# A change to a kernel

A Trainium2 kernel in raw Bass. Each change is traced through the code before it is run; then its result is given, and at the end why.

## The inputs

From the reference program:

~~~python
kernel_name = 'mk_prb_d1_jaxref_r4_513f70'
~~~

The reference program's inputs, by name, type and shape:

~~~text
L0_attn_x: float32 [1, 2048, 512]
L0_attn_slope_rate: float32 [16, 1, 1]
L0_attn_W_qkvu: float32 [2048, 512]
L0_attn_W_out: float32 [512, 512]
L0_ffn_w_router: float32 [512]
L0_ffn_wq: float32 [512, 2048]
L0_ffn_bq: float32 [2048]
L0_ffn_wk: float32 [512, 1024]
L0_ffn_bk: float32 [1024]
L0_ffn_wv: float32 [512, 1024]
L0_ffn_bv: float32 [1024]
L0_ffn_wo: float32 [2048, 512]
L0_ffn_w_gate: float32 [512, 2048]
L0_ffn_w_up: float32 [512, 2048]
L0_ffn_w_down: float32 [2048, 512]
L0_ffn_ln1_w: float32 [512]
L0_ffn_ln2_w: float32 [512]
~~~

## The kernel

This version passes the check below. Parts that the changes do not touch are left out, as marked.

~~~python
import math
import concourse.bass as bass
from concourse import mybir
from contextlib import ExitStack
P = 128
N_TOK, DM = 2048, 512
NH, DH = 16, 32
NK = DM // P
GROUP = 256
G = N_TOK // GROUP
CH = GROUP // P
N_TILES = N_TOK // P
SEL = N_TOK // 8
NS = SEL // P
FH, FKV, FD = 16, 8, 128
# ... lines 16 to 22 stand in the diff
    f32, f32r, bf16, i32 = mybir.dt.float32, mybir.dt.float32r, mybir.dt.bfloat16, mybir.dt.int32
    ALU, ACT = mybir.AluOpType, mybir.ActivationFunctionType
    V, S, T, Q = nc.vector, nc.scalar, nc.tensor, nc.gpsimd
    x_t = x.rearrange("(n p) d -> n p d", p=P)
# ... lines 27 to 33 left out
    with ctx:
        start_of_sbuf, end_of_sbuf = nc.sbuf_base + 31 & ~31, nc.sbuf_usable_end
        def at(name, kb, shape, dt=f32):
            offset = start_of_sbuf + int(kb * KB)
            size = math.prod(shape[1:]) * (2 if dt == bf16 else 4)
            assert offset + size <= end_of_sbuf, name
            return nc.alloc_sbuf_tensor_at(name, shape, dt, offset=offset)
        W_SPLIT = {q: tuple(at(f"W{q}{part}", 16 * n + 8 * i, [P, NK, DM], f32r) for i, part in enumerate("hl"))
                   for n, q in enumerate("KQVU")}
        raw = [at(f"raw{i}", kb, [P, 4, DM]) for i, kb in enumerate((124, 0, 8))]
        whi = [at(f"whi{i}", 16 + 16 * i, [P, 4, DM], f32r) for i in range(3)]
        wlo = [at(f"wlo{i}", 24 + 16 * i, [P, 4, DM], f32r) for i in range(3)]
        xTh, xTl = (at(n, kb, [P, 2, NK, GROUP], f32r) for n, kb in (("xTh", 64), ("xTl", 72)))
        KR = at("KR", 64, [P, FKV, SEL])
        x1, delta = (at(n, kb, [P, NS, DM]) for n, kb in (("x1", 64), ("delta", 68)))
        KT, QT, VT, UT = ([at(f"{n}{p}", 80 + 16 * p + 4 * i, [P, CH, DM] if n == "VT" else [P, NK, GROUP]) for p in range(2)]
                          for i, n in enumerate(("KT", "QT", "VT", "UT")))
        raw_w = {q: at(f"raw_{q}", kb, [P, NK, DM]) for q, kb in (("K", 80), ("V", 88), ("Q", 96), ("U", 104))}
        staged = at("staged", 80, [P, 2, 2 * SEL])
        rope1, rope2 = (at(n, kb, [P, 2, SEL]) for n, kb in (("rope1", 88), ("rope2", 90)))
        QR = [at(f"QR{i}", kb, [P, 4, SEL]) for i, kb in enumerate((112, 158, 96, 104))]
# ... lines 55 to 61 stand in the diff
        ties = at("ties", 128, [P, N_TOK], bf16)
        XA = at("XA", 132, [P, 2, NK, P])
        MR = at("MR", 154, [P, 2, 2 * P])
        hs = at("hs", 132, [P, NS, DM])
        marks = [at(f"marks{i}", 136 + 4 * i, [P, N_TOK], bf16) for i in range(2)]
        lag, ahead = (at(n, kb, [P, P]) for n, kb in (("lag", 136), ("ahead", 136.5)))
        score_rows = at("score_rows", 136, [N_TILES, P])
        dump = at("dump", 140, [P, DM])
        xsn = at("xsn", 136, [P, NS, DM])
        tab = at("tab", 140, [P, NS * 2 * FD])
        XR = [at(f"XR{i}", kb, [P, DM]) for i, kb in enumerate((140, 142, 190))]
        HTh, HTl = (at(n, kb, [P, NK, SEL], f32r) for n, kb in (("HTh", 144), ("HTl", 148)))
        CS = at("CS", 152, [P, 2, SEL])
        raw_out = at("raw_out", 144, [P, NK, DM])
        uoh, uol = ([at(f"{n}{i}", kb, [P, NK, P], f32r) for i, kb in enumerate(homes)]
                    for n, homes in (("uoh", (154, 132, 186)), ("uol", (156, 134, 188))))
        DEC, A = (at(n, kb, [P, NH, P]) for n, kb in (("DEC", 158), ("A", 166)))
        QD, KD = at("QD", 174, [P, NK, P]), at("KD", 176, [P, DM])
        qdec, sq = (at(n, kb, [P, NK, P]) for n, kb in (("qdec", 178), ("sq", 180)))
        state, state_dec = (at(n, kb, [P, NK, DH]) for n, kb in (("state", 184), ("state_dec", 186)))
        kdec = at("kdec", 182, [P, DM])
        uo = at("uo", 190, [P, 2, NK, P])
        park_l, park_h = (at(n, kb, [P, 2, NK, P], f32r) for n, kb in (("park_l", 190), ("park_h", 116)))
        sq_sum = at("sq_sum", 194.5, [P, P])
        SM, PR, PN = (at(n, kb, [P, 2, 3 * P]) for n, kb in (("SM", 166), ("PR", 169), ("PN", 172)))
        PT = at("PT", 175, [P, 2, 3 * P])
        OTh, OTl = (at(n, kb, [P, 2, SEL], f32r) for n, kb in (("OTh", 181), ("OTl", 183)))
        ao, sg = at("ao", 166, [P, NS, DM]), at("sg", 170, [P, 2, 2 * SEL])
        Woh, Wol = (at(n, kb, [P, NK, DM], f32r) for n, kb in (("Woh", 196), ("Wol", 204)))
        wr_b = at("wr_b", 214, [P, DM])
        ident = at("ident", 216, [P, P])
        below, above, ones_sq = (at(n, 216.5 + 0.25 * i, [P, P], bf16)
                                      for i, n in enumerate(("below", "above", "ones_sq")))
# ... lines 95 to 97 left out
        stats = at("stats", 220.875, [P, NX, 6])
# ... lines 99 to 101 left out
        bqkv = at("bqkv", 221.09375, [P, 2 * FKV + FH])
# ... lines 103 to 110 left out
        mv, var_eps, gain, shift, ms_all, r_all = col(2 * N_TILES), *(col(N_TILES) for _ in range(5))
        mv = mv.rearrange("p (n t) -> p n t", t=2)
        rstd = mv[:, :, 1]
# ... lines 114 to 116 left out
        score_all, n_ge, n_gt, n_eq, rank, chosen, place, before = (col(N_TILES) for _ in range(8))
# ... lines 118 to 120 left out
        def wide(w):
            return lambda i: w.rearrange("(k p) n -> p k n", p=P)[:, :, i * DM:(i + 1) * DM]
# ... lines 123 to 126 left out
        order = ["K0", "V0", "Q0", "V1", "Q1", "K1", "Q2", "O0", "Q3", "O1", "O2", "O3",
                 "G0", "U0", "G1", "U1", "D0", "G2", "U2", "D1", "G3", "U3", "D2", "D3"]
        block_of = {k: n for n, k in enumerate(order)}
# ... lines 130 to 134 left out
        unit_of_step = {1: 8, 2: 9, 3: 10, 4: 11, 5: 12, 6: 13, 8: 14, 9: 15}
        PT_AT, PV_AT, WO_AT = 2, 3, 4
        STEPS = FH + WO_AT
        late_outs = (13, 14, 15)
        out_steps = [0, 1, 2, 3, 4, 5, 7, 8, 10, 11, 12, 13, 14]
        out_at = {h: n for n, h in enumerate(out_steps)}
        bank_jobs = [("unit", u) for u in range(in_chunks)]
        for h in range(STEPS):
            bank_jobs += [("unit", unit_of_step[h])] if h in unit_of_step else []
# ... lines 144 to 147 left out
        def unit_needed(h):
            kv = h // (FH // FKV)
# ... lines 150 to 156 left out
        def value_bias(h):
            return bqkv[:, FKV + FH + h // (FH // FKV):FKV + FH + h // (FH // FKV) + 1]
# ... lines 159 to 163 left out
        load_at = {0: "Q3", 1: "O1", 3: "O2", 5: "O3", 7: "G0", 9: "U0", 10: "G1", 13: "U1", 19: "D0"}
        def ln_tiles(N):
            return [M for M in (2 * N + 7, 2 * N + 8) if NXN <= M < N_TILES]
        RANK, CHOOSE, INDEX, HIDDEN = 6, 10, 11, 12
        def ranked(N, position):
            return 4 * (N - RANK) + position if RANK <= N < RANK + N_TILES // 4 else None
        psum = ctx.enter_context(nc.psum_tensor("banks", [P, 8, 512], f32))
        B = [psum[:, n, :] for n in (0, 7, 1, 2, 4, 3, 6, 5)]
        sums = psum[:, 4:8, 0:P]
# ... lines 173 to 179 stand in the diff
            return (h % 4 + h // 4) % 4
        def by_row(h):
# ... lines 182 to 188 left out
        def chunk(tiles, N):
            return tiles[N // CH % 2][:, :, N % CH * P:(N % CH + 1) * P]
        def sems(names):
            return [ctx.enter_context(nc.semaphore(n)) for n in names.split()]
        class Chain:
            def __init__(self, eng, done):
                self.eng, self.done, self.n = eng, done, 0
            def link(self, ins):
# ... lines 197 to 203 stand in the diff
        shead_in, shid_in, wr_in, sbc_in, score_out = sems("shead_in shid_in wr_in sbc_in score_out")
        part_in, out_w_in = sems("part_in out_w_in")
        w_raw_k, w_raw_q = sems("w_k_0 w_k_1 w_k_2 w_k_3"), sems("w_q_0 w_q_1 w_q_2 w_q_3")
        w_raw = dict(zip("VU", sems("w_raw_v w_raw_u")))
        picked, scattered = sems("picked scattered")
        consts, iota_ok, masks_ok, tok_ok, lag_ok = sems("consts iota_ok masks_ok tok_ok lag_ok")
        decays_ok, dec_ok, causal_ok = sems("decays_ok dec_ok causal_ok")
        k_w_hi, k_w_lo, q_w_hi, q_w_lo, v_w_hi, v_w_lo = sems("k_w_hi k_w_lo q_w_hi q_w_lo v_w_hi v_w_lo")
        u_w_hi, u_w_lo, o_w_hi, o_w_lo = sems("u_w_hi u_w_lo o_w_hi o_w_lo")
        var_ok, rstd_ok, xn_ok, score_ok, gains_ok = sems("var_ok rstd_ok xn_ok score_ok gains_ok")
        xt_ps, xt_hi, xt_lo, proj_ps, proj_sb = sems("xt_ps xt_hi xt_lo proj_ps proj_sb")
        q_dec, kt_ps, k_dec = sems("q_dec kt_ps k_dec")
        s_ps, masked, inter_ps, kv_ps, pv_ps = sems("s_ps masked inter_ps kv_ps pv_ps")
        state_dk, state_ok, uo_ok, sq_ok, sum_sq, rms_ps, ms_ok, r_ok = sems(
            "state_dk state_ok uo_ok sq_ok sum_sq rms_ps ms_ok r_ok")
        uo_hi, uo_lo, out_ps, base_ok, final_ok = sems("uo_hi uo_lo out_ps base_ok final_ok")
        turned_ps, turned_ok, compared, tied, counted = sems("turned_ps turned_ok compared tied counted")
        rank_ok, cnt_ps, oh_ok, idx_ps, idx_ok, pick_read = sems("rank_ok cnt_ps oh_ok idx_ps idx_ok pick_read")
        dve_chain, pool_chain, state_zero = sems("dve_chain pool_chain state_zero")
        fw_hi, fw_lo = sems("fw_hi fw_lo")
        var_s_ok, r_s_ok, hs_ok, ht_ps, tab_ps = sems("var_s_ok r_s_ok hs_ok ht_ps tab_ps")
        cs_ok, ht_hi, ht_lo, sel_ok = sems("cs_ok ht_hi ht_lo sel_ok")
        unit_ps, unit_b, rope_ok, value_ok = sems("unit_ps unit_b rope_ok value_ok")
        sc_ps, sm_ok, exp_ok, pn_ok, pt_ps, pt_ok = sems("sc_ps sm_ok exp_ok pn_ok pt_ps pt_ok")
        sum_ok, ot_ps, ot_hi, ot_lo, wo_ps = sems("sum_ok ot_ps ot_hi ot_lo wo_ps")
        gate_exp, gate_ok = sems("gate_exp gate_ok")
        ao_ok, g_ps, u_ps, sg_ok, mt_ok, mt_hi, mt_lo = sems("ao_ok g_ps u_ps sg_ok mt_ok mt_hi mt_lo")
        down_ps, delta_ok = sems("down_ps delta_ok")
        def last_use(b):
            if b < 3:
                return proj_ps, NPROJ * (G - 1) + 2 * (b + 2)
            k, i = order[b - 3][0], int(order[b - 3][1])
# ... lines 236 to 239 left out
        def proj_tiles(N):
            group = N // CH + 1
            return [NPROJ * group + PER_SLOT * (N % CH) + i for i in range(PER_SLOT)] if group < G else []
        def unit_at(N, position):
            return 4 * (N - (N_TILES - CH)) + position if N >= N_TILES - CH else None
        slots_of_chunks = range(-CH, N_TILES)
        block = ctx.enter_context(nc.Block())
        @block.sync
        def _(sp):
# ... lines 249 to 255 stand in the diff
            def store_ln(M):
                sp.wait_ge(rstd_ok, M + 1)
                sp.dma_start(ln_all[M].rearrange("(p t) -> p t", t=2), mv[:, M, :]).then_inc(ln_out[M % 2], 16)
            def load_turned(M):
                if M >= NXN + 2:
                    sp.wait_ge(xt_lo, M - 1)
                sp.dma_start(XA[:, M % 2].rearrange("p k t -> p (k t)"), xT_t[M]).then_inc(xa_in[M % 2], 16)
                sp.wait_ge(ln_out[M % 2], 16 * ((M - NXN) // 2 + 1))
                sp.dma_start(MR[:, M % 2, :], ln_all[M].partition_broadcast(P)).then_inc(xa_in[M % 2], 16)
            def store_uo(N):
                sp.wait_ge(uo_lo, N + 1)
                for part, src in enumerate((park_h, park_l)):
                    sp.dma_start(uo_all[N, part], src[:, N % 2].bitcast(f32).rearrange("p k m -> p (k m)"))\
                        .then_inc(uo_out[N % 2], 16)
            def load_uo(N):
# ... lines 271 to 274 left out
                elif N == 2:
                    sp.wait_ge(state_ok, N_TILES - 1)
                else:
                    sp.wait_ge(out_ps, N - NUO + 1)
                sp.wait_ge(uo_out[N % 2], 32 * (N // 2 + 1))
                for part, dst in enumerate((uoh, uol)):
                    sp.dma_start(dst[N % NUO][:].bitcast(f32).rearrange("p k m -> p (k m)"), uo_all[N, part])\
                        .then_inc(ur_in[N % NUO], 16)
            def load_x_again(N):
                if N < 2:
                    sp.wait_ge(tab_ps, 1)
                elif N < NXR:
                    for c in range(2):
                        sp.wait_ge(uo_out[c], 32 * N_TILES // 2)
                else:
                    sp.wait_ge(stored[N % NXR], 16 * (N // NXR))
                sp.dma_start(XR[N % NXR][:], x_t[N]).then_inc(xr_in[N % NXR], 16)
            def store(N):
                sp.wait_ge(final_ok, N + 1)
                sp.dma_start(out_t[N], XR[N % NXR][:]).then_inc(stored[N % NXR], 16)
            def load_block(b):
                k = order[b]
# ... lines 297 to 303 left out
            load_x(0)
            sp.dma_start(shead, s_head.partition_broadcast(P)).then_inc(shead_in, 16)
            load_x(1)
            sp.dma_start(shid, s_hid).then_inc(shid_in, 16)
            for k in range(NK):
                sp.dma_start(raw_w["K"][:, k, :], WT_v[:, k, DM:2 * DM]).then_inc(w_raw_k[k], 16)
            load_x(2)
            for k in range(NK):
                sp.dma_start(raw_w["Q"][:, k, :], WT_v[:, k, 0:DM]).then_inc(w_raw_q[k], 16)
            load_x(3)
            sp.dma_start(raw_w["V"][:], WT_v[:, :, 2 * DM:3 * DM]).then_inc(w_raw["V"], 16)
            sp.dma_start(wr_b[:], w_router.partition_broadcast(P)).then_inc(wr_in, 16)
            sp.dma_start(raw_w["U"][:], WT_v[:, :, 3 * DM:4 * DM]).then_inc(w_raw["U"], 16)
            load_x(4)
# ... lines 318 to 330 stand in the diff
                if NXN < N + XT_AHEAD + 1 < N_TILES:
                    load_turned(N + XT_AHEAD + 1)
                if N == RANK - 1:
# ... lines 334 to 336 left out
                    for s in range(NXN):
                        sp.wait_ge(xn_out[s], 16 * (N_TILES // NXN))
                    sp.dma_start(s_bc[:], scores.partition_broadcast(P)).then_inc(sbc_in, 16)
                if N == RANK + 2:
                    for dst, src in ((bqkv[:, 0:FKV], bk), (bqkv[:, FKV:FKV + FH], bq), (bqkv[:, FKV + FH:], bv),
# ... lines 342 to 363 left out
            for h in range(STEPS):
                if h in out_at:
                    n = out_at[h]
                    load_uo(n + NUO)
# ... lines 368 to 371 left out
                if h in load_at:
                    load_block(block_of[load_at[h]])
            for b in range(block_of["D0"] + 1, len(order)):
                load_block(b)
                if b == block_of["D0"] + 1:
                    for N in late_outs:
                        store(N)
            for c in range(NXR):
                sp.wait_ge(stored[c], 16 * len(range(c, N_TILES, NXR)))
        @block.scalar
        def _(act):
# ... lines 383 to 393 left out
            def xt_high(M):
                if M < NXN:
                    act.wait_ge(xt_ps, M + 1)
                    src = tiles4(xt_bank(M)[:])
                else:
                    act.wait_ge(xt_ok, M - NXN + 1)
                    src = XA[:, M % 2]
                act.wait_ge(proj_ps, NPROJ * max(M // CH - 1, 0))
                S.activation(xTh[:, M // CH % 2, :, M % CH * P:(M % CH + 1) * P], src, ACT.Copy).then_inc(xt_hi, 1)
            def evacuate(tile):
# ... lines 404 to 406 left out
                if j == 0:
                    used = CH * max(g - 1, 0)
                    if name == "K":
                        act.wait_ge(q_w_lo if g else k_w_lo, NK), act.wait_ge(s_ps, used), act.wait_ge(kt_ps, used)
                    if name == "Q":
                        act.wait_ge(q_w_lo, NK), act.wait_ge(s_ps, used), act.wait_ge(q_dec, used)
# ... lines 413 to 426 left out
            def mean_square(N):
                act.wait_ge(rms_ps, N + 1)
                S.activation(ms_all[:, N:N + 1], rms_bank(N)[:, 0:1], ACT.Identity, bias=eps_rms).then_inc(ms_ok, 1)
# ... lines 430 to 441 left out
            def block_hi(b):
                act.wait_ge(raw_in[b % 3], 16 * (b // 3 + 1))
                act.wait_ge(*last_use(b))
                S.activation(halves(b)[0][:], raw[b % 3][:], ACT.Copy).then_inc(fw_hi, 1)
# ... lines 446 to 481 left out
            for N in slots_of_chunks:
                tiles = proj_tiles(N)
                if N == N_TILES - 3:
                    block_hi(0)
# ... lines 486 to 492 stand in the diff
                if N == N_TILES - 3:
                    block_hi(1)
                if N == N_TILES - 2:
                    block_hi(3)
                if N + XT_AHEAD < N_TILES:
                    xt_high(N + XT_AHEAD)
                count_marks(ranked(N, 1))
# ... lines 500 to 507 stand in the diff
                if N >= 0:
                    act.wait_ge(uo_ok, N + 1)
# ... lines 510 to 515 left out
                if N == N_TILES - 3:
                    block_hi(2)
                if N == N_TILES - 2:
                    block_hi(4)
            act.wait_ge(sel_ok, NS)
            S.activation(gate, sel_score, ACT.Exp, scale=-1.0).then_inc(gate_exp, 1)
            def base(N):
                act.wait_ge(xr_in[N % NXR], 16 * (N // NXR + 1)), act.wait_ge(gains_ok, 1)
                S.activation(XR[N % NXR][:], XR[N % NXR][:], ACT.Identity, scale=gain[:, N:N + 1],
# ... lines 525 to 532 left out
            for h in range(STEPS):
                p, g = h - PT_AT, h - PV_AT
                if h == 1:
                    block_hi(block_of["Q2"])
                if h < FH:
# ... lines 538 to 544 left out
                if h == 1:
                    mean_square(N_TILES - 1)
                if 0 <= p < FH:
# ... lines 548 to 551 left out
                if h < FH - 2:
# ... lines 553 to 555 left out
                if h in hi_after:
                    block_hi(block_of[hi_after[h]])
                if 0 <= g < FH:
                    act.wait_ge(ot_ps, g + 1)
# ... lines 560 to 566 stand in the diff
                ins = S.activation(ao[:, t, :], B[6 + t][:], ACT.Copy, scale=gate[:, t:t + 1])
            ins.then_inc(ao_ok, 1)
            base(late_outs[0])
            base(late_outs[1])
            hidden_high(1)
            block_hi(block_of["G1"])
            base(late_outs[2])
            for j in range(4):
# ... lines 575 to 580 left out
                block_hi(block_of[f"G{j}"] + 3) if block_of[f"G{j}"] + 3 < len(order) else None
# ... lines 582 to 586 left out
                for b in range(block_of[f"G{j}"] + 4, (block_of[f"G{j + 1}"] if j < 3 else len(order)) + 3):
                    if b < len(order):
                        block_hi(b)
        @block.vector
        def _(dve):
            ch = Chain(dve, dve_chain)
            V.memset(minus_half, -0.5)
            V.memset(mean1, 1.0 / DM)
            V.memset(eps_rms, 1e-6).then_inc(consts, 1)
# ... lines 596 to 602 stand in the diff
                s = M % NX
                dve.wait_ge(rstd_ok, M + 1)
# ... lines 605 to 611 stand in the diff
                if M:
                    dve.wait_ge(score_ok, M)
                V.tensor_tensor_reduce(out=dump[:], in0=XN[M % NXN][:], in1=wr_b[:], scale=1.0, scalar=0.0, op0=ALU.mult,
                                       op1=ALU.add, accum_out=score_all[:, M:M + 1]).then_inc(score_ok, 1)
            def gains():
                ch.link(V.tensor_tensor(shift, mv[:, :, 0], rstd, ALU.mult))
                V.tensor_scalar(gain, rstd, 1.0, None, ALU.add)
                V.tensor_scalar(shift, shift, -1.0, None, ALU.mult).then_inc(gains_ok, 1)
            def xt_low(M):
                at = slice(M % CH * P, (M % CH + 1) * P)
                dve.wait_ge(xt_hi, M + 1)
                src = tiles4(xt_bank(M)[:]) if M < NXN else XA[:, M % 2]
                V.tensor_tensor(xTl[:, M // CH % 2, :, at], src, xTh[:, M // CH % 2, :, at].bitcast(f32),
                                ALU.subtract).then_inc(xt_lo, 1)
            def turned_norm(M):
                dve.wait_ge(xa_in[M % 2], 32 * ((M - NXN) // 2 + 1))
                both = MR[:, M % 2, :].rearrange("p (m t) -> p m t", t=2)
                V.tensor_tensor(XA[:, M % 2], XA[:, M % 2], both[:, :, 0].unsqueeze(1).to_broadcast([P, NK, P]),
                                ALU.subtract).then_inc(xt_sub, 1)
                dve.wait_ge(xt_sub, M - NXN + 1)
                V.tensor_tensor(XA[:, M % 2], XA[:, M % 2], both[:, :, 1].unsqueeze(1).to_broadcast([P, NK, P]),
                                ALU.mult).then_inc(xt_ok, 1)
            def scores_turned():
                dve.wait_ge(turned_ps, 1)
                V.tensor_copy(score_rows[:], pick_bank[0:N_TILES, 0:P]).then_inc(turned_ok, 1)
            def first_weights_lo(q, high, done, quarters=range(NK)):
                for k in quarters:
                    dve.wait_ge(high, k + 1)
                    V.tensor_tensor(W_SPLIT[q][1][:, k, :], raw_w[q][:, k, :], W_SPLIT[q][0][:, k, :].bitcast(f32),
                                    ALU.subtract).then_inc(done, 1)
# ... lines 642 to 655 left out
            def choose_tokens():
                dve.wait_ge(counted, N_TILES), dve.wait_ge(tied, N_TILES)
                ch.link(V.tensor_tensor(rank, n_ge, n_eq, ALU.add))
                V.tensor_scalar(chosen, rank, float(SEL), None, ALU.is_lt)
                V.tensor_scalar(chosen_b[:], rank, float(SEL), None, ALU.is_lt).then_inc(rank_ok, 1)
            def place_tokens():
                dve.wait_ge(cnt_ps, 1), dve.wait_ge(rank_ok, 1)
                ch.link(V.tensor_copy(n_gt, pick_bank[:, N_TILES:2 * N_TILES]))
                ch.link(V.tensor_tensor_scan(before, n_gt, n_ge, 0.0, ALU.add, ALU.bypass))
                ch.link(V.tensor_tensor(before, before, n_gt, ALU.subtract))
                V.tensor_tensor(place, pick_bank[:, 0:N_TILES], before, ALU.add).then_inc(pick_read, 1)
                ch.link(V.tensor_scalar(n_eq, chosen, -float(N_TOK), float(N_TOK), ALU.mult, ALU.add))
                dve.wait_ge(pick_read, 1)
                ch.link(V.tensor_tensor(place, place, n_eq, ALU.add))
# ... lines 670 to 672 left out
            def token_indices():
                dve.wait_ge(idx_ps, 1)
                V.tensor_copy(idx_f, pick_bank[:, 0:2 * NS]).then_inc(pick_read, 1)
                dve.wait_ge(pick_read, 2)
                for t in range(NS):
                    ins = V.scalar_tensor_tensor(out=idx[:, t:t + 1], in0=idx_f[:, 2 * t + 1:2 * t + 2],
                                                 scalar=float(P), in1=idx_f[:, 2 * t:2 * t + 1], op0=ALU.mult,
                                                 op1=ALU.add)
                ins.then_inc(idx_ok, 1)
            def mask(N):
                dve.wait_ge(s_ps, N + 1), dve.wait_ge(pv_ps, N), dve.wait_ge(dec_ok, 1)
                for r in range(4):
                    heads = slice(NK * r, NK * r + NK)
                    V.tensor_tensor(A[:, heads, :], tiles4(score_banks[r][:]), DEC[:, heads, :], ALU.mult)\
                        .then_inc(masked, 1)
# ... lines 688 to 690 left out
            def new_state(N):
                dve.wait_ge(kv_ps, N + 1), dve.wait_ge(state_dk, N + 1)
                V.tensor_tensor(state[:], turn_bank[:, 0:P].rearrange("p (k e) -> p k e", k=NK), state_dec[:], ALU.add)\
                    .then_inc(state_ok, 1)
# ... lines 695 to 699 left out
            def squares_summed(N):
                dve.wait_ge(sq_ok, N + 1), dve.wait_ge(rms_ps, N)
                V.tensor_reduce(out=sq_sum[:], in_=sq[:].rearrange("p k m -> p m k"), axis=mybir.AxisListType.X,
                                op=ALU.add).then_inc(sum_sq, 1)
            def normed(n, src):
# ... lines 705 to 707 left out
                ch.link(ins)
                V.tensor_scalar(ms_s, sumsq, 1.0 / DM, 1e-6, ALU.mult, ALU.add).then_inc(var_s_ok, 1)
# ... lines 710 to 713 left out
            def hidden_low(n):
                for k in range(NK):
                    dve.wait_ge(ht_hi, NK // 2 * n + k // 2 + 1)
                    V.scalar_tensor_tensor(out=HTl[:, k, :], in0=B[k // 2][:, (k % 2) * SEL:(k % 2 + 1) * SEL],
                                           scalar=ln12[:, n, k:k + 1], in1=HTh[:, k, :].bitcast(f32), op0=ALU.mult,
                                           op1=ALU.subtract).then_inc(ht_lo, 1)
# ... lines 720 to 729 left out
            def low_of(dst, src, high, done):
                V.tensor_tensor(dst, src, high.bitcast(f32), ALU.subtract).then_inc(done, 1)
            def stage(u):
                k, p = units[u]
                if k[0] == "V":
                    return
                n = kq_count(u) - 1
                dve.wait_ge(unit_ps, u + 1), dve.wait_ge(cs_ok, 1), dve.wait_ge(part_in, 16 * 5)
                if n:
                    dve.wait_ge(rope_ok, n)
                half = P // 2
                for i in range(2):
                    head = 4 * int(k[1]) + 2 * p + i + (FKV if k[0] == "Q" else 0)
                    src, bias = job_bank("unit", u)[:, i * SEL:(i + 1) * SEL], bqkv[:, head:head + 1]
                    V.scalar_tensor_tensor(out=rope1[:, i, :], in0=src, scalar=bias, in1=CS[:, 0, :], op0=ALU.add,
                                           op1=ALU.mult)
                    for a, b in ((0, half), (half, 0)):
                        ins = V.scalar_tensor_tensor(out=rope2[a:a + half, i, :], in0=src[b:b + half],
                                                     scalar=bias[b:b + half], in1=CS[b:b + half, 1, :], op0=ALU.add,
                                                     op1=ALU.mult)
                ins.then_inc(unit_b, 1)
                if u >= in_chunks:
                    dve.wait_ge(unit_b, n + 1)
                    V.tensor_tensor(unit_dst(u), rope1[:], rope2[:], ALU.add).then_inc(rope_ok, 1)
            def in_position(N, position):
                compare(ranked(N, position))
                u = unit_at(N, position)
                if u is not None:
                    stage(u)
            def uo_low(N):
                dve.wait_ge(uo_hi, N + 1)
                low_of(park_l[:, N % 2], uo[:, N % 2], park_h[:, N % 2], uo_lo)
            def final(N):
                dve.wait_ge(out_ps, N + 1), dve.wait_ge(base_ok, N + 1)
                dve.wait_ge(r_ok, 1 + N // (N_TILES // 2))
                V.scalar_tensor_tensor(out=XR[N % NXR][:], in0=job_bank("out", N)[:], scalar=r_all[:, N:N + 1],
                                       in1=XR[N % NXR][:], op0=ALU.mult, op1=ALU.add).then_inc(final_ok, 1)
# ... lines 767 to 769 left out
            for M in range(CH):
                ln_stats(M)
            for M in range(CH):
                ln_norm(M)
            first_weights_lo("K", k_w_hi, k_w_lo, (0,))
            for M in range(CH):
# ... lines 776 to 778 left out
            for M in range(CH, NXN):
                ln_stats(M)
            for M in range(CH, NXN):
                ln_norm(M)
            first_weights_lo("V", v_w_hi, v_w_lo)
            xt_low(CH)
            first_weights_lo("U", u_w_hi, u_w_lo)
            ln_stats(NXN)
            router(0)
            ln_norm(NXN)
            for N in slots_of_chunks:
                if N >= 0:
# ... lines 791 to 799 stand in the diff
                if N == HIDDEN:
                    dve.wait_ge(picked, 16 * 2 * NS)
                    normed(0, xsn)
                for M in ln_tiles(N) if N > -CH else []:
                    ln_stats(M)
# ... lines 805 to 810 stand in the diff
                    key_decayed(N)
                for M in ln_tiles(N) if N > -CH else []:
                    router(M - NXN)
                    ln_norm(M)
                if N == RANK - 2:
                    for M in range(N_TILES - NXN, N_TILES):
                        router(M)
# ... lines 818 to 828 stand in the diff
                    place_tokens()
                if N < N_TILES - CH:
# ... lines 831 to 838 left out
                if N >= N_TILES - CH:
# ... lines 840 to 844 left out
            for h in range(STEPS):
                g = h - PV_AT
                if h < FH:
# ... lines 848 to 853 left out
                                                     op1=ALU.min, accum_out=ntop[:, h % 2, t:t + 1])
                    ins.then_inc(sm_ok, 1)
# ... lines 856 to 861 stand in the diff
                        dve.wait_ge(pn_ok, h - 1)
                    V.reciprocal(pinv[:, h % 2, :], psum_[:, h % 2, :]).then_inc(sum_ok, 1)
                if FH - 2 <= h < FH:
                    dve.wait_ge(sum_ok, h + 1), dve.wait_ge(pt_ps, h - 1)
                    for t, cols in ((0, slice(0, P)), (1, slice(P, 3 * P))):
# ... lines 867 to 873 stand in the diff
                if 0 <= g < FH:
                    dve.wait_ge(ot_hi, g + 1)
                    if g >= 2:
                        dve.wait_ge(wo_ps, g - 1)
                    V.scalar_tensor_tensor(out=OTl[:, g % 2, :], in0=B[5][:, 0:SEL], scalar=value_bias(g),
                                           in1=OTh[:, g % 2, :].bitcast(f32), op0=ALU.add, op1=ALU.subtract)\
                        .then_inc(ot_lo, 1)
                if h == 1:
                    dve.wait_ge(gate_exp, 1)
                    ch.link(V.tensor_scalar(gate, gate, 1.0, None, ALU.add))
                    V.reciprocal(gate, gate).then_inc(gate_ok, 1)
            dve.wait_ge(wo_ps, FH)
            for t in range(NS):
                ins = V.tensor_tensor(x1[:, t, :], xsn[:, t, :], B[6 + t][:], ALU.add)
            ch.link(ins)
# ... lines 889 to 912 left out
        def _(pool):
# ... lines 914 to 935 left out
            def ln_rstd(tiles):
                pool.wait_ge(var_ok, tiles[-1] + 1), pool.wait_ge(consts, 1)
                s = slice(tiles[0], tiles[-1] + 1)
                Q.tensor_tensor(rstd[:, s], var_eps[:, s], minus_half[:, s], ALU.pow).then_inc(rstd_ok, len(tiles))
            def out_rms(part):
                pool.wait_ge(ms_ok, (part + 1) * N_TILES // 2)
# ... lines 942 to 946 left out
            def out_weights_lo():
                pool.wait_ge(o_w_hi, 1)
                for k in range(NK):
                    ins = Q.tensor_tensor(Wol[:, k, :], raw_out[:, k, :], Woh[:, k, :].bitcast(f32), ALU.subtract)
                ins.then_inc(o_w_lo, 1)
            def q_decayed(N):
                pool.wait_ge(inter_ps, N), pool.wait_ge(decays_ok, 3), pool.wait_ge(proj_sb, NPROJ * (N // CH) + 4)
                Q.tensor_tensor(qdec[:], chunk(QT, N), QD[:], ALU.mult).then_inc(q_dec, 1)
            def state_decayed(N):
                pool.wait_ge(state_ok, N), pool.wait_ge(state_zero, 1), pool.wait_ge(decays_ok, 3)
# ... lines 957 to 968 left out
            def block_lo(b):
                pool.wait_ge(fw_hi, b + 1)
                high, low = halves(b)
                for k in range(4):
                    ins = Q.tensor_tensor(low[:, k, :], raw[b % 3][:, k, :], high[:, k, :].bitcast(f32), ALU.subtract)
                ins.then_inc(fw_lo, 1)
            for M in range(CH):
                ln_rstd([M])
            Q.memset(state[:], 0.0).then_inc(state_zero, 1)
            ln_rstd(range(CH, NXN))
            pool.wait_ge(decays_ok, 4)
            for n in range(NH):
                ins = Q.affine_select(out=DEC[:, n, :], in_=DEC[:, n, :], compare_op=ALU.is_ge, fill=0.0, base=0,
# ... lines 982 to 991 stand in the diff
                    gather()
                if N == N_TILES // 2 + 1:
                    out_rms(0)
                if N == N_TILES - 3:
                    block_lo(0)
                    block_lo(1)
                if N == N_TILES - 2:
                    block_lo(2)
                    rotated(0)
                    block_lo(3)
# ... lines 1002 to 1005 left out
                if N == N_TILES - 1:
                    block_lo(4)
                    rotated(4)
                    rotated(6)
                    block_lo(5)
# ... lines 1011 to 1019 left out
            for h in range(STEPS):
                if h == 1:
                    block_lo(block_of["Q2"])
                if h in hi_after:
# ... lines 1024 to 1031 stand in the diff
                if t == 0:
                    for c in range(NXR):
                        pool.wait_ge(stored[c], 16 * len(range(c, N_TILES, NXR)))
# ... lines 1035 to 1038 left out
        def _(pe):
# ... lines 1040 to 1044 left out
            def transposed(M):
# ... lines 1046 to 1048 left out
                for k in range(NK):
                    ins = T.transpose(xt_bank(M)[:, k * P:(k + 1) * P], XN[M][:, k * P:(k + 1) * P], ident[:])
                ins.then_inc(xt_ps, 1)
            def project(tile):
# ... lines 1053 to 1055 left out
                if i == 0 and g:
                    pe.wait_ge(xt_lo, CH * (g + 1))
# ... lines 1058 to 1062 left out
                if tile == 0:
                    pe.wait_ge(xt_hi, CH)
                    for n, (w, xt) in enumerate(((w_split[0], xTh), (w_split[0], xTl), (w_split[1], xTh))):
                        for k, half in ((k, half) for k in range(NK) for half in range(2)):
                            if half == 0 and n != 1:
                                pe.wait_ge(k_w_lo if n else k_w_hi, k + 1)
                            if n == 1 and k == half == 0:
                                pe.wait_ge(xt_lo, CH)
# ... lines 1071 to 1090 left out
                                           start=m % steps == 0, stop=m % steps == steps - 1)
                    if step == steps - 1:
                        ins.then_inc(proj_ps, 1)
# ... lines 1094 to 1099 stand in the diff
                    pe.wait_ge(pick_read, 1)
                if N == INDEX + 1:
                    pe.wait_ge(pick_read, 2)
                for j in range(NK):
                    for r in range(4):
                        rows = slice(DH * r, DH * r + DH)
                        ins = T.matmul(score_banks[r][:, j * P:(j + 1) * P], chunk(KT, N)[rows, j, :],
                                       chunk(QT, N)[rows, j, :], start=True, stop=True)
# ... lines 1108 to 1115 stand in the diff
                bank_free(("out", N))
                for k in range(NK):
                    ins = split_matmuls(job_bank("out", N)[:], (uoh[N % NUO][:, k, :], uol[N % NUO][:, k, :]), (Woh[:, k, :], Wol[:, k, :]),
                                        k == 0, k == NK - 1)
                ins.then_inc(out_ps, 1)
            def keys_turned(N):
                pe.wait_ge(xt_lo, NXN), pe.wait_ge(state_ok, N)
                for k in range(NK):
# ... lines 1124 to 1130 stand in the diff
                for j in range(NK):
                    for r in range(4):
                        rows, c = slice(DH * r, DH * r + DH), DH * column_of(4 * j + r)
# ... lines 1134 to 1136 left out
                for h in range(NH):
                    c = DH * column_of(h)
                    ins = T.matmul(sum_of(h // 4)[c:c + DH], VT[N // CH % 2][:, N % CH, DH * h:DH * h + DH],
                                   A[:, by_row(h), :], start=False, stop=True, skip_group_check=True)
                ins.then_inc(pv_ps, 1)
            def new_keys_values(N):
                pe.wait_ge(k_dec, N + 1)
                for h in range(NH):
                    j, r = h // 4, h % 4
                    cols = slice(DH * h, DH * h + DH)
                    ins = T.matmul(turn_bank[DH * r:DH * r + DH, j * DH:(j + 1) * DH], kdec[:, cols],
                                   VT[N // CH % 2][:, N % CH, cols], start=True, stop=True)
                ins.then_inc(kv_ps, 1)
            def scores_turned():
                pe.wait_ge(score_ok, N_TILES), pe.wait_ge(masked, 4 * RANK)
                T.transpose(pick_bank[0:N_TILES, 0:P], score_all, ident[:]).then_inc(turned_ps, 1)
            def count_chosen():
                pe.wait_ge(rank_ok, 1), pe.wait_ge(tok_ok, 1), pe.wait_ge(masked, 4 * CHOOSE + 4)
                T.matmul(pick_bank[:, 0:N_TILES], above[:], chosen_b[:], start=True, stop=True)
                T.matmul(pick_bank[:, N_TILES:2 * N_TILES], ones_sq[:], chosen_b[:], start=True, stop=True)\
                    .then_inc(cnt_ps, 1)
            def index_chosen():
                pe.wait_ge(oh_ok, 1), pe.wait_ge(masked, 4 * INDEX + 4)
                for t in range(NS):
                    for n in range(N_TILES):
                        ins = T.matmul(pick_bank[:, 2 * t:2 * t + 2], one_hot[:, n, t * P:(t + 1) * P], tok2[:, n, :],
                                       start=n == 0, stop=n == N_TILES - 1)
                ins.then_inc(idx_ps, 1)
            def rotations_turned():
                pe.wait_ge(picked, 16 * 2 * NS), pe.wait_ge(masked, 4 * HIDDEN + 8)
# ... lines 1167 to 1202 left out
            def unit(u):
                k, p = units[u]
                b = block_of[k]
# ... lines 1206 to 1233 left out
            for N in slots_of_chunks:
                if N < 0:
# ... lines 1236 to 1241 left out
                        transposed(N + XT_AHEAD)
                    in_position(N, 3)
# ... lines 1244 to 1253 stand in the diff
                    hidden_transposed(0)
                if N == RANK - 1:
# ... lines 1256 to 1265 stand in the diff
                    new_keys_values(N)
                in_position(N, 3)
            for h in range(STEPS):
                if h == 0:
                    pe.wait_ge(ms_ok, N_TILES - 1)
                if h < FH:
                    kv = h // (FH // FKV)
                    pe.wait_ge(rope_ok, kq_count(unit_needed(h) - 1)), pe.wait_ge(masked, 4 * N_TILES)
# ... lines 1274 to 1281 left out
                if h in unit_of_step:
                    unit(unit_of_step[h])
# ... lines 1284 to 1286 left out
                if 0 <= p < FH:
                    pe.wait_ge(pn_ok, p + 1), pe.wait_ge(pt_ok, p), pe.wait_ge(ms_ok, N_TILES)
# ... lines 1289 to 1293 left out
                g = h - PV_AT
                if 0 <= g < FH:
                    kv = g // (FH // FKV)
# ... lines 1297 to 1303 left out
                if g >= 0:
                    b = block_of[f"O{g // 4}"]
# ... lines 1306 to 1309 left out
                    for t in range(NS):
                        rows = slice(t * P, (t + 1) * P)
                        ins = split_matmuls(B[6 + t][:], (OTh[:, g % 2, rows], OTl[:, g % 2, rows]),
                                            (high[:, g % 4, :], low[:, g % 4, :]), g == 0, g == FH - 1)
# ... lines 1314 to 1319 left out
            def gate_up(j):
                for k, done, first in (("G", g_ps, 0), ("U", u_ps, 2)):
                    b = block_of[f"{k}{j}"]
# ... lines 1323 to 1331 left out
            def down(j):
                b = block_of[f"D{j}"]
# ... lines 1334 to 1345 left out
            for k in order[block_of["G0"]:]:
# ... lines 1347 to 1351 left out
def kernel(**inputs):
# ... lines 1353 to 1356 left out
    rows = W["L0_attn_x"].reshape(N_TOK, DM)
# ... lines 1358 to 1360 left out
    own = np.arange(DM).reshape(NK, 4, DH)
    turned = np.concatenate([np.roll(own[j], j, axis=0).ravel() for j in range(NK)])
    qkvu = W["L0_attn_W_qkvu"]
    qkvu = np.concatenate([qkvu[:3 * DM], qkvu[3 * DM:][turned]])
# ... lines 1365 to 1368 left out
    data = {
        "x": rows, "xT": rows.reshape(N_TILES, P, NK, P).transpose(0, 3, 2, 1).reshape(N_TOK, DM), "WT": qkvu.T, "WoT": W["L0_attn_W_out"][:, turned].T,
# ... lines 1371 to 1374 left out
    data["bq"], data["bk"], data["bv"] = (tile_major(data[n], m) for n, m in (("bq", FH), ("bk", FKV), ("bv", FKV)))
# ... lines 1376 to 1380 left out
    ln_all = nc.dram_tensor("ln_all", [N_TILES, 2 * P], mybir.dt.float32).ap()
    xn_all = nc.dram_tensor("xn_all", [N_TOK, DM], mybir.dt.float32).ap()
    uo_all = nc.dram_tensor("uo_all", [N_TILES, 2, P, DM], mybir.dt.float32).ap()
    out = nc.dram_tensor("out", [N_TOK, DM], mybir.dt.float32, kind="ExternalOutput").ap()
# ... lines 1385 to 1387 left out
~~~

## The check

Each version is built for the chip and then run in the instruction-level simulator with its race detector on. The run must end, and the outputs must be finite and agree with the reference within bounds. A version can fail by a data race, a semaphore race, a deadlock, NaN or inf, wrong values, a read of memory that it has not written, or a refusal by the build. The simulator fills memory that was never written with NaN and refuses most reads of bytes that still belong to an earlier tile.

## Change 1, to the kernel above

~~~diff
--- before.py
+++ after.py
@@ -16,7 +16,7 @@
 NPROJ = 8
 PER_SLOT = NPROJ // CH
 XT_AHEAD = 4
-NX, NXN, NXR, NUO = 3, 4, 3, 3
+NX, NXN, NXR, NUO = 4, 4, 3, 3
 KB = 1024
 def build(nc, x, xT, WT, WoT, s_hid, s_head, w_router, wq, bq, wk, bk, wv, bv, wo, w_gate, w_up,
           w_down, ln1, ln2, rope, scores, ln_all, xn_all, uo_all, out):
@@ -55,7 +55,7 @@
         MTh, MTl = ([at(f"MT{i}{part}", kb, [P, 4, SEL], f32r) for i, kb in enumerate(homes)]
                     for part, homes in (("h", (112, 158, 96, 104)), ("l", (116, 162, 100, 108))))
         VA = [at(f"VA{i}", kb, [P, NS, DM]) for i, kb in enumerate((92, 120))]
-        X = at("X", 120, [P, NX, DM])
+        X = [at(f"X{i}", kb, [P, DM]) for i, kb in enumerate((120, 122, 124, 112))]
         XN = [at(f"XN{i}", kb, [P, DM]) for i, kb in enumerate((126, 128, 130, 212))]
         s_bc = at("s_bc", 120, [P, N_TOK])
         one_hot = at("one_hot", 120, [P, N_TILES, SEL], bf16)
@@ -173,7 +173,7 @@
         score_banks = [B[0], B[1], B[6], B[7]]
         out_bank, turn_bank, pick_bank, tab_bank = B[4], B[5], B[0], B[6]
         def rms_bank(N):
-            return pick_bank if N == N_TILES - 2 else out_bank
+            return pick_bank if N in (N_TILES - 3, N_TILES - 2) else out_bank
         def sum_of(j):
             return sums[:, j, :]
         def column_of(h):
@@ -197,7 +197,7 @@
                 self.n += 1
                 ins.then_inc(self.done, 1)
                 self.eng.wait_ge(self.done, self.n)
-        x_in, xn_out = sems("x_in_0 x_in_1 x_in_2"), sems("xn_out_0 xn_out_1 xn_out_2 xn_out_3")
+        x_in, xn_out = sems("x_in_0 x_in_1 x_in_2 x_in_3"), sems("xn_out_0 xn_out_1 xn_out_2 xn_out_3")
         ln_out, xt_sub, xt_ok = sems("ln_out_0 ln_out_1"), *sems("xt_sub xt_ok")
         xa_in, uo_out = (sems(f"{n}_even {n}_odd") for n in ("xa_in", "uo_out"))
         xr_in, stored, raw_in, ur_in = (sems(f"{n}_0 {n}_1 {n}_2") for n in ("xr_in", "stored", "raw_in", "ur_in"))
@@ -249,7 +249,7 @@
             def load_x(M):
                 if M >= NX:
                     sp.wait_ge(xn_ok, M - NX + 1)
-                sp.dma_start(X[:, M % NX, :], x_t[M]).then_inc(x_in[M % NX], 16)
+                sp.dma_start(X[M % NX][:], x_t[M]).then_inc(x_in[M % NX], 16)
             def store_xn(M):
                 sp.wait_ge(xn_ok, M + 1)
                 sp.dma_start(xn_t[M], XN[M % NXN][:]).then_inc(xn_out[M % NXN], 16)
@@ -318,13 +318,14 @@
             for M in range(NXN):
                 store_xn(M)
             load_x(NXN + 1)
+            load_x(NXN + 2)
             sp.dma_start(raw_out[:], WoT_v).then_inc(out_w_in, 16)
             for N in slots_of_chunks:
                 if N == -1:
                     load_turned(N + XT_AHEAD + 1)
                 for M in ln_tiles(N):
-                    if M + 2 < N_TILES:
-                        load_x(M + 2)
+                    if M + 3 < N_TILES:
+                        load_x(M + 3)
                     store_ln(M)
                 for M in ln_tiles(N):
                     store_xn(M)
@@ -486,7 +487,7 @@
                 in_position(N, 0, tiles)
                 count_marks(ranked(N, 0))
                 in_position(N, 1, tiles)
-                if 1 <= N < N_TILES - 1:
+                if 1 <= N < N_TILES - CH:
                     mean_square(N - 1)
                 if N == HIDDEN + 1:
                     hidden_high(0)
@@ -500,8 +501,9 @@
                 if N == -2:
                     weights_hi("U", u_w_hi)
                 in_position(N, 2, tiles)
+                if N >= N_TILES - CH:
+                    mean_square(N - 1)
                 if N == N_TILES - 1:
-                    mean_square(N - 1)
                     block_hi(5)
                 if N == 1:
                     out_weights_hi()
@@ -560,7 +562,8 @@
                     if g >= 2:
                         act.wait_ge(wo_ps, g - 1)
                     S.activation(OTh[:, g % 2, :], B[5][:, 0:SEL], ACT.Identity, bias=value_bias(g)).then_inc(ot_hi, 1)
-            block_hi(block_of["U0"])
+                if h == FH + 1:
+                    block_hi(block_of["U0"])
             act.wait_ge(var_s_ok, 2)
             act.wait_ge(gate_ok, 1)
             for t in range(NS):
@@ -596,7 +599,7 @@
             def ln_stats(M):
                 s = M % NX
                 dve.wait_ge(x_in[s], 16 * (M // NX + 1))
-                ch.link(V.bn_stats(stats[:, s, :], X[:, s, :]))
+                ch.link(V.bn_stats(stats[:, s, :], X[s][:]))
                 ch.link(V.bn_aggr(mv[:, M, :], stats[:, s, :]))
                 V.tensor_scalar(var_eps[:, M:M + 1], mv[:, M, 1:2], 1e-5, None, ALU.add).then_inc(var_ok, 1)
             def ln_norm(M):
@@ -605,7 +608,7 @@
                 if M >= NXN:
                     dve.wait_ge(xn_out[M % NXN], 16 * (M // NXN)), dve.wait_ge(score_ok, M - NXN + 1)
                     dve.wait_ge(xt_ps, min(M - NXN + 1, NXN))
-                V.tensor_scalar(XN[M % NXN][:], X[:, s, :], mv[:, M, 0:1], rstd[:, M:M + 1], ALU.subtract,
+                V.tensor_scalar(XN[M % NXN][:], X[s][:], mv[:, M, 0:1], rstd[:, M:M + 1], ALU.subtract,
                                 ALU.mult).then_inc(xn_ok, 1)
             def router(M):
                 dve.wait_ge(wr_in, 16), dve.wait_ge(xn_ok, M + 1)
@@ -791,9 +794,10 @@
                     mask(N)
                 if N == -1:
                     xt_low(N + XT_AHEAD)
-                if 1 <= N < N_TILES - 1:
+                if N == INDEX:
+                    token_indices()
+                if 1 <= N < N_TILES - CH:
                     squares_summed(N - 1)
-                if N >= 1:
                     uo_low(N - 1)
                 if N == CHOOSE:
                     choose_tokens()
@@ -805,6 +809,9 @@
                 if 0 <= N < N_TILES - 2:
                     key_decayed(N)
                 in_position(N, 0)
+                if N >= N_TILES - CH:
+                    squares_summed(N - 1)
+                    uo_low(N - 1)
                 if NXN <= N + XT_AHEAD < N_TILES:
                     turned_norm(N + XT_AHEAD)
                 if N == N_TILES - 2:
@@ -818,11 +825,7 @@
                 if N == RANK - 1:
                     gains()
                     scores_turned()
-                if N == INDEX:
-                    token_indices()
                 in_position(N, 1)
-                if N == N_TILES - 1:
-                    squares_summed(N - 1)
                 if CH + 1 < N + XT_AHEAD < N_TILES:
                     xt_low(N + XT_AHEAD)
                 if N == CHOOSE:
@@ -856,6 +859,8 @@
                 if h == 0:
                     squares_summed(N_TILES - 1)
                     uo_low(N_TILES - 1)
+                if h <= PV_AT and h in unit_of_step:
+                    stage(unit_of_step[h])
                 if h < FH:
                     dve.wait_ge(exp_ok, h + 1)
                     if h >= 2:
@@ -867,7 +872,7 @@
                         ins = V.tensor_scalar(PN[:, h % 2, cols], PR[:, h % 2, cols], pinv[:, h % 2, t:t + 1], None,
                                               ALU.mult)
                     ins.then_inc(pn_ok, 1)
-                if h in unit_of_step:
+                if h > PV_AT and h in unit_of_step:
                     stage(unit_of_step[h])
                 if h in out_at:
                     final(out_at[h])
@@ -982,10 +987,10 @@
                                       pattern=[[1, P]], channel_multiplier=-1)
             ins.then_inc(dec_ok, 1)
             for N in slots_of_chunks:
+                if N >= 0:
+                    q_decayed(N)
                 if ln_tiles(N):
                     ln_rstd(ln_tiles(N))
-                if N >= 0:
-                    q_decayed(N)
                 if N == HIDDEN:
                     rows_rms(0)
                 if N == INDEX:
@@ -1024,8 +1029,9 @@
                     block_lo(block_of[hi_after[h]])
                 if h == 2:
                     out_rms(1)
+            block_lo(block_of["U0"])
             rows_rms(1)
-            for b in (block_of["U0"], *range(block_of["G1"], len(order))):
+            for b in range(block_of["G1"], len(order)):
                 block_lo(b)
             for t in range(NS):
                 pool.wait_ge(delta_ok, t + 1)
@@ -1094,6 +1100,8 @@
             def score(N):
                 pe.wait_ge(proj_sb, NPROJ * (N // CH) + 6), pe.wait_ge(masked, 4 * N)
                 pe.wait_ge(uo_ok, N), pe.wait_ge(sq_ok, N)
+                if N == N_TILES - 1:
+                    pe.wait_ge(ms_ok, N - 1)
                 if N == RANK:
                     pe.wait_ge(turned_ok, 1)
                 if N == CHOOSE + 1:
@@ -1108,8 +1116,8 @@
                 ins.then_inc(s_ps, 1)
             def rms(N):
                 pe.wait_ge(sum_sq, N + 1), pe.wait_ge(consts, 1)
-                if N == N_TILES - 2:
-                    pe.wait_ge(masked, 4 * N_TILES)
+                if N in (N_TILES - 3, N_TILES - 2):
+                    pe.wait_ge(masked, 4 * N + 8)
                 T.matmul(rms_bank(N)[:, 0:1], sq_sum[:], mean1, start=True, stop=True).then_inc(rms_ps, 1)
             def project_out(N):
                 pe.wait_ge(o_w_hi, 1), pe.wait_ge(o_w_lo, 1), pe.wait_ge(ur_in[N % NUO], 32 * (N // NUO + 1))
@@ -1124,7 +1132,7 @@
                     ins = T.transpose(turn_bank[:, k * P:(k + 1) * P], chunk(KT, N)[:, k, :], ident[:])
                 ins.then_inc(kt_ps, 1)
             def attend(N):
-                pe.wait_ge(q_dec, N + 1), pe.wait_ge(state_ok, N), pe.wait_ge(state_zero, 1), pe.wait_ge(ms_ok, min(N, N_TILES - 2))
+                pe.wait_ge(q_dec, N + 1), pe.wait_ge(state_ok, N), pe.wait_ge(state_zero, 1), pe.wait_ge(ms_ok, min(N, N_TILES - 3))
                 pe.wait_ge(proj_sb, NPROJ * (N // CH) + 6), pe.wait_ge(masked, 4 * N + 4)
                 if N == HIDDEN + 1:
                     pe.wait_ge(ht_hi, NK // 2), pe.wait_ge(ht_lo, NK), pe.wait_ge(cs_ok, 1)
@@ -1244,10 +1252,12 @@
                     continue
                 score(N)
                 in_position(N, 0)
+                if N == INDEX:
+                    index_chosen()
                 if N < N_TILES - 1:
                     keys_turned(N)
                 in_position(N, 1)
-                if 1 <= N < N_TILES - 1:
+                if 1 <= N < N_TILES - CH:
                     rms(N - 1)
                 if N == HIDDEN + 1:
                     rotations_turned()
@@ -1256,10 +1266,8 @@
                     scores_turned()
                 if N == CHOOSE:
                     count_chosen()
-                if N == INDEX:
-                    index_chosen()
                 in_position(N, 2)
-                if N == N_TILES - 1:
+                if N >= N_TILES - CH:
                     rms(N - 1)
                 attend(N)
                 if N < N_TILES - 1:
~~~

### Trace

1. Hunks in order:
 - NX 3→4: X slots, `stats` [P,4,6], the `% NX` indices.
 - X becomes four tensors at 120, 122, 124, 112 KB.
 - `rms_bank`: tiles 13 and 14 use `pick_bank` (B[0]); the rest use `out_bank`.
 - A fourth `x_in` semaphore; `load_x` uses the list.
 - SP: extra `load_x(6)`, loop `load_x(M + 3)`.
 - ACT: `mean_square(13)` moves after position 2 of N=14; `block_hi(U0)` moves to h=17.
 - DVE: `X[s][:]`; `token_indices` after `mask(11)`; at N≥14 `squares_summed` and `uo_low` follow position 0; stages for h≤4 precede the `exp_ok` wait.
 - Pool: `q_decayed` before `ln_rstd`; `block_lo(U0)` before `rows_rms(1)`.
 - PE: `score(15)` waits `ms_ok`; rms waits `masked, 4 * N + 8`; attend's `ms_ok` cap is 13; `index_chosen` after position 0; `rms(13)` after position 2.

2. Space. Each X is 512*4 = 2 KB: 120–122, 122–124, 124–126 (the old footprint), and 112–114. At 112 stand QR[0] and MTh[0]. `raw_w["U"]` ends at 112, UT[1] is 108–112, park_h starts at 116. The last X[3] read is `ln_norm(15)` at N=4 (2*4+7=15). QR[0] is first wanted by units at N≥14, so no lifetimes meet. `stats` grows from 72 to 96 bytes and ends at 220.96875 KB. The neighbour is in lines 99 to 101, left out; printed `bqkv` at 221.09375 is clear of it. Printed semaphores total about 147 against the 256 on the core, of which some are reserved.

3. X loads by hand. Up front: 0–3 with no wait, 4 at xn_ok≥1, 5 at ≥2, 6 at ≥3. `ln_tiles(-2)`=[4] gives load 7 at xn_ok≥4; `ln_tiles(-1)`=[5,6] gives 8 at ≥5 and 9 at ≥6; M=12 gives 15 at ≥12. Tiles 0..15 are each loaded once. Could load 9 block SP in a cycle? It wants `ln_norm(5)`, which wants rstd of [5,6] (loads 5 and 6 are out), `xn_out[1]`≥16 (`store_xn(1)` was issued up front), and `score_ok`≥2. None is behind it on SP. Load 11 at N=0 wants xn_ok≥8, `ln_norm(7)`, needing `xn_out[3]`≥16: also out. The threshold M equals the old one. Slot 0 count for tile 12 is 16*4=64, after loads 0, 4, 8, 12. Each reload waits for the norm that consumed the previous load, so increments cannot mix.

4. Pool order. Does `q_decayed(N)` before `ln_rstd` close a cycle? N=0 needs inter_ps 0 and proj_sb≥4, group 0 work from N=-2. N=1 needs inter_ps≥1, `attend(0)`, which needs masked 4, q_dec 1 and earlier state. DVE `ln_norm(9)` at N=1 waits for Pool, but `attend(0)` needs DVE only through N=0. Middle, N=4: q_decayed needs inter_ps 4 from `attend(3)`; projection there is group 2 and wants xt_lo 6, set at DVE N=1. No cycle.

5. B[0] for `rms(13)`. PE at N=14 runs score(14), positions 0–2, rms(13), attend(14). rms waits masked≥4*13+8=60, every increment through `mask(14)`, so the DVE readers of B[0] are done. ACT reads in `mean_square(13)` after rms_ps≥14. The next write of B[0] is `score(15)`: `pe.wait_ge(ms_ok, N - 1)` is ≥14, exactly after mean_square(13). For rms(14), 4*14+8=64, as before; the h loop opens with ms_ok≥15.

6. Is attend's smaller wait enough? Sums cover physical banks 4..7, and `out_bank` is physical 4. attend(14) waits ms_ok≥13, which is mean_square(12), the last rms read in `out_bank`. For attend(15) tiles 13 and 14 lie in physical bank 0, outside the sums. The PSUM collision rule in the Trainium skill's "PSUM — Partial Sum Buffer" goes by bank and quadrant, and different banks run clean.

7. Cycle at N=14: rms(13) wants sum_sq≥14, now after DVE `stage(0)`, which wants unit_ps≥1. PE issues position 0 before rms. stage needs rope_ok only when n>0. `squares_summed(13)` wants rms_ps≥13, issued at N=13. ACT reaches mean_square(13) after positions 0–2 and `block_hi(3)`; order[0] is used by units PE issues before rms. `block_hi(4)` comes after it. N=15 is the same: stage at position 0, sum_sq 15, rms(14), mean_square(14), then block_hi(5). SP's `store_uo(13)` gets uo_lo≥14 a little later, and unit 0 uses weights loaded before. The bodies of bank_free and unit are left out; no printed wait points back.

8. Index move. PE at N=11: score, position 0, index_chosen (oh_ok, masked≥48). DVE runs mask(11), giving 48, then token_indices on idx_ps≥1. Who raises oh_ok? `place_tokens()` runs at DVE N=10; lines 670 to 672, its tail, are left out, but no printed DVE work between N=10 and the new point is skipped. PE position 0 must not need later DVE work: group 6 was already started at N=10, and its xt_lo≥14 is at DVE N=9. `score(12)` waits `pick_read, 2`, guarding B[0]. Pool's gather, after q_decayed(11) (inter_ps≥11, attend(10)), still waits on the indices. `squares_summed(10)` comes after, and PE rms(10) after index_chosen: consistent.

9. Stages at h=1..4. PE issues scores for h, then `unit(unit_of_step[h])`, then the p part on pn_ok≥h-1, which DVE set at step h-2. So stage(8) at h=1 waits for a unit behind nothing DVE does later in h=1. Removed ahead of it: exp_ok≥h+1, a guard for `psum_`, not for QR or rope buffers. QR[1] at 158 lies on DEC, read by DVE itself. QR[2] at 96 lies on KT[1]; by h=3 sc_ps waits put PE past score(15), and matmuls finish in program order by the skill's "TensorE: Matmul & The Clock Gate". rope1 and rope2 (88–92) lie on VT[0], while tiles 14 and 15 use VT[1]. Unit 10 wants K1, split at N=15 on ACT and Pool.

10. U0 (block 13, raw[1]): loaded at SP h=9. At ACT h=17 last_use(13) concerns O2, whose last head g=11 is PE step h=15. Pool waits fw_hi≥14, then rows_rms(1). D0's load at h=19 reuses raw[1] later. G0 must be split first; hi_after is left out, and G0 loads at h=7, well before 17. Mid-loop placement adds no wait on rows_rms.

11. New operands: `X[s][:]` is [P,512] in SBUF, legal for bn_stats and tensor_scalar; `load_x` fills it before x_in is met.

12. Forecast: no fault follows from printed lines. The riskiest new access is rms(13) in the score bank, closed by masked≥60 before it and `pe.wait_ge(ms_ok, N - 1)` after it. The residual risks are the hidden neighbour of `stats` and hidden bank jobs. A pass is expected.

Verdict before the run: it passes the check (chance of passing: 83 in 100).

### Result

The version failed with a semaphore race.

~~~text
SemaphoreRace: SP (I-242) waits for semaphore $109 ln_out_1 >= 16, which can be met by SP (I-219) (incremented it to 16) and also by SP (I-231) (incremented it to 32): on hardware the wait may pass after either.
~~~

## Trying a fix

Only `load_turned(5)`, at N=0, waits for `ln_out_1` >= 16. `store_ln(5)` (I-219) supplies that count; `store_ln(7)` (I-231, to 32) is already issued. Before the change, `load_x(8)` followed `store_ln(5)` on SP, and rstd of [7, 8] needed `ln_stats(8)`. So load 8's completion ordered `store_ln(5)` before `store_ln(7)`'s issue, hence before I-242. `load_x(M + 3)` issues load 8 ahead of `store_ln(5)`; load 9 is first awaited at DVE N=1, so that order is lost. A repair must put load 8 behind `store_ln(5)` again. Storing first in the loop does so for every tile and keeps four slots. Later rounds were covered: before `load_turned(N + 5)`, load 2N+8 covers stores through 2N+4, enough from N=1 while loads last; afterwards awaited XA loads cover the rest.

~~~diff
--- before.py
+++ after.py
@@ -325,7 +325,7 @@
                     load_turned(N + XT_AHEAD + 1)
                 for M in ln_tiles(N):
+                    store_ln(M)
                     if M + 3 < N_TILES:
                         load_x(M + 3)
-                    store_ln(M)
                 for M in ln_tiles(N):
                     store_xn(M)
~~~

The loop now gives load 7, store 5, load 8, store 6, load 9: the passing kernel's interleaving, with the looser four-slot thresholds. `store_ln(7)` again needs load 8, which follows `store_ln(5)`. No cycle appears: stores 2N+7 and 2N+8 need loads through 2N+8, issued one round earlier, and Pool's earlier `q_decayed(N)` needs only `attend(N - 1)`. Space and counts are unchanged. The main risk is a second fault in the moved late-phase work or left-out lines. Chance of passing: 77 in 100.

The patched version passed the check.

The run confirms that the swap ends the race; the patched version was not run on a chip. It cures the fault, keeping four slots and the extra early load. It gives up issuing load M + 3 before `store_ln(M)`'s wait on `rstd_ok`. Two forecast phrases are false: `q_decayed(N)` also waits for `decays_ok` and `proj_sb`, and loads 5 and 6 precede the loop, not "one round earlier". Nor is it true that a repair "must put load 8 behind `store_ln(5)` again": a wait on SP for `ln_out_1` >= 16 between `store_ln(5)` and `store_ln(7)` would order the two stores as well. No other printed place needs mending.

## Why change 1 failed

An increment that a wait did not count is safe when ordered after the wait or after the increments counted. Queue order alone does not order completions. The strongly ordered increment described in the Trainium skill's "DMA: Bandwidth & Descriptors" supports the proof through a later 16-engine copy, and the pass fits a checker that credits it. The same page adds that two DMAs in flight on one semaphore can fill the count early: a chip could then broadcast stale `ln_all[5]` into `MR`.

The trace in hindsight. The forecast before the first run was wrong. Step 3 went wrong: it walked the loads, found "Each reload waits for the norm that consumed the previous load, so increments cannot mix", which is true, and applied that test only to the loads' own semaphores. No step visited `ln_out`, although `store_ln(M)` stands directly below the changed `load_x(M + 3)`.

Step 3 treated the longer prefetch as a question of slots, thresholds and cycles. It was assumed that moving a load one tile earlier removes no order for its neighbours. Writing out SP's N=-1 and N=0 would have shown it: load 8, store 5, load 9, store 6; then load 10, store 7, load 11, store 8, then the odd wait. Asking what proves store 5 landed before store 7 starts, or before that wait, finds nothing.

The first even wait is safe because `load_turned(4)` runs at the start of N=-1, before `store_ln(6)`. The thresholds recounted in step 3 stand, and the patched version keeps them.

Step 12's "no fault follows from printed lines" is false, since the race follows from the printed loop. Steps 1 and 9 misread `h <= PV_AT`: `PV_AT` is 3, so the stages move at h=1 to 3, and the stage at h=4 keeps its place. Step 9 also credits DVE with `pn_ok` at step h-2, but the printed DVE code raises it only at h=14 and 15. Step 6 calls `mean_square(12)` the last rms read in `out_bank`, but `mean_square(15)` reads there later. None of the slips in steps 1, 6 and 9 bears on the race.

To carry over. When a change moves a DMA in its queue, list the queue's DMAs in the new order. For every semaphore on which a wait counts one DMA while a later one is already issued, name what proves that the counted DMA landed before the later one was issued, or at the latest before the wait; a moved load may have been that proof.
